# A change to a kernel

A Trainium2 kernel in raw Bass. Each change is traced through the code before it is run; then its result is given, and at the end why.

## The inputs

The reference program's inputs, by name, type and shape:

~~~text
x: float32 [6250, 64]
src: int32 [206250]
dst: int32 [206250]
edge_attr_64: float32 [206250, 64]
L0_gnn_u: float32 [16, 32]
L0_gnn_W1: float32 [128, 128]
L0_gnn_b1: float32 [128]
L0_gnn_W2: float32 [128, 128]
L0_gnn_b2: float32 [128]
L0_gnn_Wa: float32 [128, 224]
L0_gnn_ba: float32 [128]
L0_gnn_Wb: float32 [64, 128]
L0_gnn_bb: float32 [64]
~~~

## The kernel

This version passes the check below. Parts that the changes do not touch are left out, as marked.

~~~python
import concourse.bass as bass
from concourse import mybir
from contextlib import ExitStack
N, E, D, H, DU = 6250, 206250, 64, 128, 32
P = 128
TILE = 128
TPG = 4
GE = TILE * TPG
RING = 8
NG = -(-E // GE)
NT = NG * TPG
PAIRS = -(-NG // 2)
WIN = 64
GPP = 4
RB = -(-N // (P * 2)) * 2
NROWS = P * RB
RU = -(-N // P)
NKEPT = P * RU
RCH = 4
NCH = -(-RB // RCH)
HALVES = [(0, 7), (7, NCH)]
C = H + 1
SCRAP = N
GRING, GLEAD = 4, 3
NACC = 3
ZLEAD = 4
OLAG = 8
NSETS = 4
ZQ = 5
ZFIRST, ZMID = 9, 2
ZAFTER = (0, 1, 1, 1, 1, 1, 2, 2)
EPS = 1e-5
assert ZFIRST + ZMID + sum(ZAFTER) == ZQ * NSETS and NG <= P * GPP and N + P < NROWS and N + WIN <= NROWS
def chunk_rows(c0, c1):
    return RCH * c0, min(RCH * c1, RB)
def kept_rows(c0, c1):
    return RCH * c0, min(RCH * c1, RU)
LAST_SORTED = 370
NBIN = RU
LO = P
BA = 7
CAP = 4
OVER = 32
SLOTS = NBIN * CAP + OVER
PW = 2 * P
W = C + 1
BLOCK = 32
QLAG, VREAD, VBC, VMASK, VSUM, VLAG = 6, 7, 6, 7, 8, 5
ODD = 192
NS = ODD * TPG
PACK = 16
NPACK = NS // PACK
MAGIC = 12582912.0
PAIR = 2
UNITS = -(-NBIN // PAIR)
UNIT_RING = 2
def is_sorted(g):
    return 2 < g < LAST_SORTED and g % 2 == 1
def is_plain(g):
    return 0 <= g < NG and not is_sorted(g)
PLAIN = [g for g in range(NG) if is_plain(g)]
BINNED = [g for g in range(NG) if is_sorted(g)]
PLAIN_NO = {g: n for n, g in enumerate(PLAIN)}
BINNED_NO = {g: n for n, g in enumerate(BINNED)}
NH = len(BINNED)
BLOCKS = [BINNED[k:k + BLOCK] for k in range(0, NH, BLOCK)]
# ... lines 67 to 79 left out
SCATTER, SCATTERS = scatter_table()
def unit_steps():
    at = {}
    firsts = [block[-1] + VREAD + 2 for block in BLOCKS]
    for k in range(len(BLOCKS)):
        for q in range(UNITS):
            span = firsts[k + 1] - firsts[k] if k + 1 < len(BLOCKS) else UNITS
            even = 2 if span >= 2 * UNITS else 1
            s = firsts[k] + even * (span * q // (even * UNITS))
            at.setdefault(s, []).append((k, q))
    return at
UNITS_AT = unit_steps()
STEPS = max(max(UNITS_AT) + 2, NG + VSUM + 1)
CONSTS = 16
DERIVED = 8
XBB_STEP = 200
UNIT_NO = {kq: n for n, kq in enumerate(kq for s in sorted(UNITS_AT) for kq in UNITS_AT[s])}
def units_until(s):
    return sum(len(u) for at, u in UNITS_AT.items() if at <= s)
def arrived(m):
    order = sorted(UNIT_NO, key=UNIT_NO.get)[:m + 1]
    return sum(unit_bins(q)[1] for n, (_, q) in enumerate(order) if n % UNIT_RING == m % UNIT_RING)
def unit_bins(q):
    return PAIR * q, min(PAIR, NBIN - PAIR * q)
assert LO * NBIN == NKEPT >= N and P < SLOTS <= PW and NG + max(VSUM, VLAG) < STEPS and LAST_SORTED <= 2 * ODD
assert NBIN == BA * BA and PACK * BA <= P and NS % (4 * PACK) == 0 and max(len(u) for u in UNITS_AT.values()) == 1
def build(nc, x, src_cols, dst_cols, src_rows, dst_rows, ea, u, w1t, b1, w2t, b2, wat, ba, wbt, bb, out):
    f32, bf16, i32, u16 = mybir.dt.float32, mybir.dt.bfloat16, mybir.dt.int32, mybir.dt.uint16
    ALU = mybir.AluOpType
    ACT = mybir.ActivationFunctionType
    AX = mybir.AxisListType
    ds = bass.ds
    table = nc.dram_tensor("p_table", (NROWS, H), f32, kind="Internal").ap()
    sums = [nc.dram_tensor(f"sums{k}", (NROWS, C), f32, kind="Internal").ap() for k in range(NSETS)]
    rows_src = nc.dram_tensor("rows_src", (P * GPP, GE), u16, kind="Internal").ap()
    rows_dst = nc.dram_tensor("rows_dst", (P * GPP, GE), bf16, kind="Internal").ap()
    slots = nc.dram_tensor("slots", (NH, SLOTS, TPG * W), f32, kind="Internal").ap()
    ctx = ExitStack()
    with ctx:
        def sb(name, shape, dt):
            return ctx.enter_context(nc.sbuf_tensor(name, shape, dt))
        def sem(name):
            return ctx.enter_context(nc.semaphore(name))
# ... lines 123 to 130 left out
        RW = GPP * GE
        KC = RCH * C
# ... lines 133 to 135 left out
        SQ = RB * D
        regA = sb("regA", [P, max(2 * RW + SQ, o3)], f32)
        src_ri = regA[:, 0:RW].bitcast(i32).rearrange("p (b e) -> p b e", e=GE)
        dst_ri = regA[:, RW:2 * RW].bitcast(i32).rearrange("p (b e) -> p b e", e=GE)
        sq = regA[:, 2 * RW:2 * RW + SQ].rearrange("p (r f) -> p r f", f=D)
        far = regA[:, 2 * RW:2 * RW + RW // 2].bitcast(bf16)
        R = regA[:, 0:o1].rearrange("p (q e) -> p q e", q=RING)
        scat = regA[:, o1:o2].rearrange("p (s t c) -> p s t c", s=4, c=C)
        X = regA[:, o2:o3].rearrange("p (s t f) -> p s t f", s=GRING, f=H)
        SA = regA[:, 0:NACC * NSETS * KC].rearrange("p (s k c) -> p s k c", s=NACC, k=NSETS)
        regB = sb("regB", [P, max(RB * H, NBIN * C)], f32)
        p_sb = regB[:, 0:RB * H].rearrange("p (r f) -> p r f", f=H)
        acc = regB[:, 0:NBIN * C].rearrange("p (b c) -> p b c", c=C)
        WC = 4 * GE + 2 * TPG * PW + 4 * TPG * W + UNIT_RING * PAIR * TPG * (W + LO)
        regC = sb("regC", [P, WC], f32)
        def parts():
            at = [0]
            def take(width):
                at[0] += width
                assert at[0] <= WC
                return regC[:, at[0] - width:at[0]]
            return take
        take = parts()
        srcI = take(NT).bitcast(i32)
        quot = take(NS)
        A1 = take(NS * BA // 2).bitcast(bf16).rearrange("p (a c) -> p a c", c=BA)
        A2 = take(NS * BA // 2).bitcast(bf16).rearrange("p (a c) -> p a c", c=BA)
        spill = take(4 * PACK * BA).bitcast(bf16).rearrange("p (s a c) -> p s a c", s=2, a=4)
        take = parts()
        S = take(4 * GE).rearrange("p (s t e) -> p s t e", s=4, t=TPG)
        perm = take(2 * TPG * PW).rearrange("p (s t c) -> p s t c", s=2, t=TPG)
        slot_sb = take(4 * TPG * W).rearrange("p (s h t c) -> p s h t c", s=2, h=2, t=TPG)
        BR = take(UNIT_RING * PAIR * TPG * W).rearrange("p (s b t c) -> p s b t c", s=UNIT_RING, b=PAIR, t=TPG)
        oh2 = take(2 * PAIR * TPG * LO).rearrange("p (s b t c) -> p s b t c", s=2, b=PAIR, t=TPG)
        take = parts()
        s2 = take(KC)
        s1 = take(2 * KC).rearrange("p (k c) -> p k c", k=2)
        agg = take(2 * GE).rearrange("p (s r f) -> p s r f", s=2, f=H)
        aggT = take(2 * GE).rearrange("p (s e) -> p s e", s=2)
        zT = take(2 * GE).rearrange("p (s e) -> p s e", s=2)
        binF = sb("binF", [P, NS], f32)
        unitF = sb("unitF", [P, NS], f32)
        src16 = sb("src16", [P, GPP, GE], u16)
        dstR = sb("dstR", [P, GPP, GE], bf16)
        srcF = sb("srcF", [P, NT], f32)
        dB, sB = dstR, src16
        toscrap = sb("toscrap", [P, NT], f32)
        base = sb("base", [1, P * GPP], i32)
        L = sb("L", [P, RING, H], f32)
        h1 = sb("h1", [P, 2, GE], f32)
        h2 = sb("h2", [P, 2, TPG, W], f32)
        cnt = sb("cnt", [P, RING, TPG], f32)
        extra = sb("extra", [P, 2, TPG], f32)
        idx = sb("idx", [P, RING, TPG], i32)
        gidx = sb("gidx", [P, GRING, TPG], i32)
        A = sb("A", [P, 2, TPG, NBIN], bf16)
        rank = sb("rank", [P, 2, TPG], f32)
        over = sb("over", [P, 2, TPG], bf16)
        V = sb("V", [P, 2, W], f32)
        vS = sb("vS", [P, 2, TILE], f32)
        vcnt = sb("vcnt", [P, 2], f32)
        vextra = sb("vextra", [P, 2], f32)
        vidx = sb("vidx", [P, 4], i32)
        vscat = sb("vscat", [P, 2, C], f32)
        gext = sb("gext", [P, TPG], f32)
        gsc = sb("gsc", [P, 2, TPG], i32)
        prefix = sb("prefix", [P, P], bf16)
        bins = sb("bins", [P, NBIN], f32)
        ranks = sb("ranks", [P, CAP], f32)
        overs = sb("overs", [P, OVER], f32)
        lows = sb("lows", [P, PAIR, LO], f32)
        same = sb("same", [PACK * BA, PACK, BA], f32)
        row16 = sb("row16", [PACK * BA, PACK], bf16)
        full = sb("full", [PACK, 1], f32)
        over16 = sb("over16", [PACK, NPACK], f32)
        spilt = sb("spilt", [PACK * BA, NPACK], bf16)
        zeros = sb("zeros", [P, NROWS // P // ZQ * C], f32)
        ident = sb("ident", [P, P], f32)
        tri = sb("tri", [P, P], f32)
        onesf = sb("onesf", [P, P], f32)
        onesb = sb("onesb", [P, P], bf16)
        winrow = sb("winrow", [P, 1], f32)
        oh_row = sb("oh_row", [P, 1], f32)
        scrapc = sb("scrapc", [P, 1], f32)
        epsc = sb("epsc", [P, 1], f32)
        midc = sb("midc", [P, 4], f32)
        w1x = sb("w1x", [P, 2, H], f32)
        w2 = sb("w2", [H, H], f32)
        wax = sb("wax", [P, 2, H], f32)
        waa = sb("waa", [H, H], f32)
        wau = sb("wau", [DU, H], f32)
        wb = sb("wb", [H, D], f32)
        u0 = sb("u0", [DU, 1], f32)
        b1b = sb("b1b", [P, H], f32)
        b2b = sb("b2b", [P, H], f32)
        b2n = sb("b2n", [P, H], f32)
        b2c = sb("b2c", [H, 1], f32)
        bac = sb("bac", [H, 1], f32)
        biasz = sb("biasz", [H, 1], f32)
        bbb = sb("bbb", [P, D], f32)
        stat = sb("stat", [P, 5, RB], f32)
        viol = sb("viol", [P, 6], f32)
        mode = sb("mode", [1, 1], i32)
        rc = sb("rc", [P, 3, RCH], f32)
        bank = ctx.enter_context(nc.psum_tensor("bank", [P, 8, 512], f32))
        psRank = bank[:, 0, 0:TPG * NBIN]
        psOver = bank[:, 0, TPG * NBIN:TPG * NBIN + TPG]
        psVrow = bank[:, 0, 256:256 + TILE]
        psVsum = bank[:, 1, PAIR * C:(PAIR + 1) * C]
        psUnit = bank[:, 1, 0:PAIR * C]
        def psL1(s):
            return bank[:, 2 + s, :]
        def psL2(s):
            return bank[:, 4 + s, :]
        psSum = bank[:, 6:8, 0:2 * C]
        def psSlot(t):
            return bank[:, 6 + t % 2, 0:2 * W].rearrange("p (h c) -> p h c", h=2)
        def psZ(c):
            return bank[:, (2, 3, 6, 7)[c % 4], :]
        x_in = [sem(f"x_in{n}") for n in range(2)]
# ... lines 256 to 323 left out
        vextra_ready = sem("vextra_ready")
        vidx_ready = sem("vidx_ready")
        vsum_done = sem("vsum_done")
        vscat_ready = sem("vscat_ready")
        unit_in = [sem(f"unit_in{k}") for k in range(UNIT_RING)]
        oh2_ready = sem("oh2_ready")
# ... lines 330 to 355 left out
        def wait(eng, s, value):
            if value > 0:
                eng.wait_ge(s, value)
        def landed(eng, g, t):
            if (g, t) in SCATTER:
                k, n = SCATTER[g, t]
                eng.wait_ge(added[k], 16 * (n + 1))
        def summed(eng, g):
            if is_plain(g):
                eng.wait_ge(sum_done, PLAIN_NO[g] + 1)
            elif is_sorted(g):
                eng.wait_ge(slot_done, TPG * (BINNED_NO[g] + 1))
        @block.sync
        def _(sp):
# ... lines 370 to 383 left out
            def zero(k):
                q = k % ZQ
                sp.dma_start(sums[k // ZQ][q * NROWS // ZQ:(q + 1) * NROWS // ZQ, :].rearrange("(p b) c -> p (b c)", p=P), zeros[:, :]).then_inc(set_zeroed[k // ZQ], 16)
            def store_p(n):
                c0, c1 = HALVES[n]
                r0, r1 = kept_rows(c0, c1)
                sp.wait_ge(p_ready, c1)
                sp.dma_start(table_v[:, r0:r1, :], p_sb[:, r0:r1, :]).then_inc(table_stored, 16)
# ... lines 392 to 408 left out
            for s in range(STEPS):
# ... lines 410 to 436 left out
                if is_sorted(s - VREAD):
                    n = BINNED_NO[s - VREAD]
                    sp.wait_ge(slot_out[n % 2], 32 * (n // 2 + 1))
                    wait(sp, vsum_done, n - 1)
                    wait(sp, vidx_ready, n - 1)
                    sp.dma_start(V[:, n % 2, :], slots[n, SLOTS - OVER:SLOTS, :].rearrange("o (t c) -> (o t) c", t=TPG)).then_inc(v_in[n % 2], 16)
                for k, q in UNITS_AT.get(s, ()):
# ... lines 444 to 454 left out
            for k in range(NSETS):
                sp.wait_ge(added[k], 16 * SCATTERS[k])
            sums_v = [sums[k][0:NKEPT, :].rearrange("(p r) c -> p (r c)", p=P) for k in range(NSETS)]
            out_v = out[0:NKEPT, :].rearrange("(p r) f -> p r f", p=P)
            for c in range(NCH + OLAG):
# ... lines 460 to 471 left out
        def _(pool):
# ... lines 473 to 507 left out
            G = nc.gpsimd
            bstep = [0]
            def whole(ins):
                bstep[0] += 1
                ins.then_inc(bin_step, 1)
                pool.wait_ge(bin_step, bstep[0])
            def floored(to, of, by):
                whole(G.tensor_scalar(to, of, 1.0 / by, -(by - 1) / (2.0 * by), ALU.mult, ALU.add))
                whole(G.tensor_scalar(to, to, MAGIC, None, ALU.add))
                whole(G.tensor_scalar(to, to, MAGIC, None, ALU.subtract))
            pool.wait_ge(src_cols_in, 16)
            G.tensor_copy(srcF[:, :], srcI[:, :]).then_inc(srcF_ready, 1)
# ... lines 520 to 522 left out
            floored(quots, odd, NBIN)
            whole(G.tensor_scalar(quots, quots, -float(NBIN), None, ALU.mult))
            G.tensor_tensor(binF[:, :].rearrange("p (i t) -> p i t", t=TPG), quots, odd, ALU.add).then_inc(binF_ready, 1)
            pool.wait_ge(binF_ready, 1)
            floored(quot, binF[:, :], BA)
            G.tensor_scalar(unitF[:, :], quot, -float(BA), None, ALU.mult).then_inc(digits_ready, 1)
            pool.wait_ge(digits_ready, 1)
            G.tensor_tensor(unitF[:, :], unitF[:, :], binF[:, :], ALU.add).then_inc(digits_ready, 1)
            pool.wait_ge(b2_in, 16)
            G.tensor_scalar(b2n[:, :], b2b[:, :], -1.0, None, ALU.mult).then_inc(b2_ready, 1)
            pool.wait_ge(mode_ready, 1)
            pool.wait_ge(table_stored, 32)
            nought = pool.alloc_register("nought")
            bound = pool.alloc_register("bound")
            pool.wait_ge(zeroed, 1)
            pool.reg_load(nought, zeros[0:1, 0:1].bitcast(i32))
            pool.reg_add(bound, nought, NROWS - 1)
            last_row = pool.alloc_register("last_row")
            pool.reg_add(last_row, nought, NROWS - 1)
            def gather(n):
                s = n % GRING
                wait(pool, gathered[s], 16 * TPG * (n // GRING))
                wait(pool, l1_done, n - GRING + 1)
                nc.gpsimd.dma_start(gidx[:, s, :], dst_cols[:, TPG * n:TPG * (n + 1)]).then_inc(gidx_ready, 16)
                pool.wait_ge(gidx_ready, 16 * (n + 1))
                for t in range(TPG):
                    nc.gpsimd.indirect_dma_start(out=X[:, s, t, :], out_offset=None, in_=table,
                                                 in_offset=bass.IndirectOffsetOnAxis(ap=gidx[:, s, t:t + 1], axis=0), bounds_check=last_row).then_inc(gathered[s], 16)
            def general_masks(g, steps=[0]):
                n = BINNED_NO[g]
                def linked(ins):
                    steps[0] += 1
                    ins.then_inc(gstep, 1)
                    pool.wait_ge(gstep, steps[0])
                nc.gpsimd.dma_start(gB[:, :], rows_src[g].partition_broadcast(P)).then_inc(gB_in, 16)
                pool.wait_ge(gB_in, 16 * (n + 1))
                wait(pool, slot_done, TPG * (n - 1))
                for t in range(TPG):
                    col = srcF[:, TPG * g + t:TPG * g + t + 1]
                    linked(nc.gpsimd.tensor_scalar(gS[:, n % 2, t, :], gB[:, t * TILE:(t + 1) * TILE], col, None, ALU.is_equal))
                    linked(nc.gpsimd.tensor_tensor(gS[:, n % 2, t, :], gS[:, n % 2, t, :], tri[:, :], ALU.mult))
                w = TILE // 2
                linked(nc.gpsimd.tensor_tensor(gT[:, :, 0:w], gS[:, n % 2, :, 0:w], gS[:, n % 2, :, w:2 * w], ALU.add))
                while w > 1:
                    w //= 2
                    linked(nc.gpsimd.tensor_tensor(gT[:, :, 0:w], gT[:, :, 0:w], gT[:, :, w:2 * w], ALU.add))
                linked(nc.gpsimd.tensor_scalar(gext[:, :], gT[:, :, 0], 1.5, scrapc[:, :], ALU.is_gt, ALU.mult))
                for t in range(TPG):
                    linked(nc.gpsimd.tensor_scalar(gsc[:, n % 2, t:t + 1], gext[:, t:t + 1], srcF[:, TPG * g + t:TPG * g + t + 1], None, ALU.max))
                nc.gpsimd.sem_inc(gS_ready, 1)
            def scatter_all(g):
                n = BINNED_NO[g]
                pool.wait_ge(slot_ready, TPG * (n + 1))
                if g - 1 >= 0:
                    for k in range(NSETS):
                        before = sum(1 for (q, t), (kk, _) in SCATTER.items() if kk == k and (q < g if is_plain(q) else q + VLAG <= g))
                        wait(pool, added[k], 16 * before)
                for t in range(TPG):
                    nc.gpsimd.indirect_dma_start(out=sums[0], out_offset=bass.IndirectOffsetOnAxis(ap=gsc[:, n % 2, t:t + 1], axis=0),
                                                 in_=slot_sb[:, n % 2, 0, t, 0:C], in_offset=None, bounds_check=bound,
                                                 compute_op=ALU.add).then_inc(gadded, 16)
                    pool.wait_ge(gadded, 16 * (TPG * n + t + 1))
            def zeroed_before(g, t):
                k, n = SCATTER[g, t]
                if n == 0:
                    pool.wait_ge(set_zeroed[k], 16 * ZQ)
            def step(s, general):
                if general and 0 <= s + GLEAD < NG:
                    gather(s + GLEAD)
                if general and is_sorted(s + 2):
                    general_masks(s + 2)
                if s < 0:
                    return
                if is_sorted(s - VLAG):
                    g = s - VLAG
                    n = BINNED_NO[g]
                    k, before = SCATTER[g, 0]
                    wait(pool, added[k], 16 * before)
                    zeroed_before(g, 0)
                    pool.wait_ge(vidx_ready, n + 1)
                    pool.wait_ge(vscat_ready, n + 1)
                    nc.gpsimd.indirect_dma_start(out=sums[k], out_offset=bass.IndirectOffsetOnAxis(ap=vidx[:, n % 4:n % 4 + 1], axis=0),
                                                 in_=vscat[:, n % 2, :], in_offset=None, bounds_check=bound,
                                                 compute_op=ALU.add).then_inc(added[k], 16)
                if is_plain(s):
                    n = PLAIN_NO[s]
                    for t in range(TPG):
                        k, before = SCATTER[s, t]
                        wait(pool, added[k], 16 * before)
                        zeroed_before(s, t)
                        if t == 0:
                            pool.wait_ge(idx_ready, n + 1)
                            pool.wait_ge(scat_ready, n + 1)
                        nc.gpsimd.indirect_dma_start(out=sums[k], out_offset=bass.IndirectOffsetOnAxis(ap=idx[:, n % RING, t:t + 1], axis=0),
                                                     in_=scat[:, n % 4, t, :], in_offset=None, bounds_check=bound,
                                                     compute_op=ALU.add).then_inc(added[k], 16)
                if general and is_sorted(s):
                    scatter_all(s)
            general = pool.value_load(mode[0:1, 0:1], min_val=0, max_val=1)
            with pool.If(general == 0):
                for s in range(NG + VLAG):
                    step(s, False)
            with pool.If(general == 1):
                pool.wait_ge(rows_stored, 32)
                for s in range(-GLEAD, NG + VLAG):
                    step(s, True)
        @block.scalar
        def _(act):
            act.dma_start(b2b[:, :], b2.partition_broadcast(P)).then_inc(b2_in, 16)
            act.dma_start(srcI[:, :], src_cols).then_inc(src_cols_in, 16)
            act.wait_ge(consts, CONSTS + DERIVED)
            for q in range(2):
                act.dma_start(wax[q * D:(q + 1) * D, q, :], wat[0:D, :]).then_inc(wz_in, 16)
            act.dma_start(waa[:, :], wat[D:D + H, :]).then_inc(wz_in, 16)
            act.dma_start(wau[:, :], wat[D + H:D + H + DU, :]).then_inc(wz_in, 16)
            act.dma_start(wb[:, :], wbt).then_inc(wz_in, 16)
            with nc.allow_non_contiguous_dma("two columns of a float per partition"):
                act.dma_start(u0[:, :], u[0:1, :].rearrange("a k -> k a")).then_inc(wz_in, 16)
                act.dma_start(bac[:, :], ba.rearrange("(k a) -> k a", a=1)).then_inc(wz_in, 16)
                act.dma_start(b2c[:, :], b2.rearrange("(k a) -> k a", a=1)).then_inc(wz_in, 16)
            act.dma_start(bbb[:, :], bb.partition_broadcast(P)).then_inc(wz_in, 16)
            act.wait_ge(ln_centred, 1)
            (a0, a1), (a2, a3) = [chunk_rows(c0, c1) for c0, c1 in HALVES]
            nc.scalar.activation(sq[:, a0:a1, :], h_sb[:, a0:a1, :], ACT.Square).then_inc(ln_squared, 1)
            act.wait_ge(ln_centred, 2)
            nc.scalar.activation(sq[:, a2:a3, :], h_sb[:, a2:a3, :], ACT.Square).then_inc(ln_squared, 1)
            act.wait_ge(ln_var, 1)
            nc.scalar.activation(stat[:, 2, a0:a1], stat[:, 1, a0:a1], ACT.Sqrt, bias=epsc[:, :], scale=1.0 / D).then_inc(ln_std, 1)
            act.wait_ge(ln_var, 2)
            nc.scalar.activation(stat[:, 2, a2:a3], stat[:, 1, a2:a3], ACT.Sqrt, bias=epsc[:, :], scale=1.0 / D).then_inc(ln_std, 1)
            act.wait_ge(src_rows_in, 16)
            nc.scalar.activation(src16[:, :, :], src_ri, ACT.Copy).then_inc(src16_ready, 1)
            for c in range(NCH):
                act.wait_ge(hT_psum, c + 1)
                r0, r1 = chunk_rows(c, c + 1)
                q = (r1 - r0) // 2
                nc.scalar.activation(hT[:, c, 0:q, :], bank[:, c % 2, 0:q * P].rearrange("p (q e) -> p q e", e=P), ACT.Copy).then_inc(hT_ready, 1)
            act.wait_ge(dstR_ready, 1)
            act.wait_ge(zeroed, 4)
            nc.scalar.activation(far, dstR[:, :, :].rearrange("p b e -> p (b e)"), ACT.Abs, bias=midc[:, 0:1]).then_inc(act_step, 1)
            act.wait_ge(act_step, 1)
            nc.scalar.activation(far, far, ACT.Relu, bias=midc[:, 1:2], accum_out=viol[:, 1:2]).then_inc(far_ready, 1)
            act.wait_ge(tiles_psum, 1)
            nc.scalar.activation(over16[:, :], bank[0:PACK, 2, 0:NPACK], ACT.Relu, bias=midc[0:PACK, 2:3], accum_out=full[0:PACK, 0:1]).then_inc(full_ready, 1)
            act.wait_ge(far_ready, 1)
            act.wait_ge(srcF_ready, 1)
            act.wait_ge(consts, CONSTS + DERIVED)
            nc.scalar.activation(toscrap[:, :], srcF[:, :], ACT.Identity, bias=scrapc[:, :], scale=-1.0).then_inc(toscrap_ready, 1)
            act.wait_ge(zb_psum, 1)
            nc.scalar.activation(biasz[:, :], bank[:, 6, 0:1], ACT.Identity, bias=bac[:, :]).then_inc(biasz_ready, 1)
            def evac_slots(g, t):
                n = BINNED_NO[g]
                act.wait_ge(slot_done, TPG * n + t + 1)
                if t == 0:
                    wait(act, slot_out[n % 2], 32 * (n // 2))
                nc.scalar.activation(slot_sb[:, n % 2, :, t, :], psSlot(t), ACT.Copy).then_inc(slot_ready, 1)
            for s in range(STEPS):
                if s < NG:
                    act.wait_ge(l1_done, s + 1)
                    wait(act, l2_done, s - 1)
                    nc.scalar.activation(h1[:, s % 2, :], psL1(s % 2), ACT.Relu).then_inc(h1_ready, 1)
                g = s - 2
                if is_plain(g):
                    n = PLAIN_NO[g]
                    act.wait_ge(sum_done, n + 1)
                    if n >= 4:
                        for t in range(TPG):
                            landed(act, PLAIN[n - 4], t)
                    nc.scalar.activation(scat[:, n % 4, :, :].rearrange("p (a t) c -> p a (t c)", a=2), psSum, ACT.Copy).then_inc(scat_ready, 1)
                if is_sorted(g):
                    evac_slots(g, 0)
                    evac_slots(g, 1)
                g = s - 1
                if is_sorted(g):
                    summed(act, g - 2)
                    nc.scalar.activation(h2[:, g % 2, :, C], srcF[:, TPG * g:TPG * (g + 1)], ACT.Copy).then_inc(key_ready, 1)
                if is_sorted(s - 2):
                    evac_slots(s - 2, 2)
                    evac_slots(s - 2, 3)
                if is_sorted(s - VSUM):
                    n = BINNED_NO[s - VSUM]
                    act.wait_ge(vsum_done, n + 1)
                    if n >= 2:
                        landed(act, BINNED[n - 2], 0)
                    nc.scalar.activation(vscat[:, n % 2, :], psVsum, ACT.Copy).then_inc(vscat_ready, 1)
            for c in range(NCH + 2):
                if c < NCH:
                    act.wait_ge(wz_in, 16 * 9)
                    act.wait_ge(aggT_psum, c + 1)
                    if c >= 2:
                        act.wait_ge(z_psum, c - 1)
                    r0, r1 = kept_rows(c, c + 1)
                    w = (r1 - r0) * P
                    nc.scalar.activation(aggT[:, c % 2, 0:w], bank[:, c % 2, 0:w], ACT.Relu, bias=b2c[:, :]).then_inc(aggT_ready, 1)
                if 1 <= c <= NCH:
                    act.wait_ge(z_psum, c)
                    if c >= 3:
                        act.wait_ge(o_psum, c - 2)
                    r0, r1 = kept_rows(c - 1, c)
                    w = (r1 - r0) * P
                    nc.scalar.activation(zT[:, (c - 1) % 2, 0:w], psZ(c - 1)[:, 0:w], ACT.Relu, bias=biasz[:, :]).then_inc(z_ready, 1)
        @block.vector
        def _(dve):
            VE = nc.vector
            count = [0]
            def link(ins):
                count[0] += 1
                ins.then_inc(dve_step, 1)
                dve.wait_ge(dve_step, count[0])
            half = (WIN - 1) / 2
            VE.memset(zeros[:, :], 0.0).then_inc(zeroed, 1)
            VE.memset(epsc[:, :], EPS).then_inc(zeroed, 1)
            VE.memset(midc[:, 0:1], -half)
            VE.memset(midc[:, 1:2], -half - 0.5).then_inc(zeroed, 1)
            VE.memset(midc[:, 2:3], -float(NBIN * CAP + OVER))
            VE.memset(x_sb[:, RU:RB, :], 0.0)
            VE.memset(viol[:, :], 0.0).then_inc(zeroed, 1)
            for n, (c0, c1) in enumerate(HALVES):
                r0, r1 = chunk_rows(c0, c1)
                dve.wait_ge(x_in[n], 16)
                dve.wait_ge(zeroed, 4)
                link(VE.tensor_reduce(stat[:, 0, r0:r1], x_sb[:, r0:r1, :], axis=AX.X, op=ALU.add))
                link(VE.tensor_scalar(stat[:, 3, r0:r1], stat[:, 0, r0:r1], 1.0 / D, None, ALU.mult))
                VE.tensor_tensor(h_sb[:, r0:r1, :], x_sb[:, r0:r1, :], stat[:, 3, r0:r1].unsqueeze(2).broadcast_to([P, r1 - r0, D]), ALU.subtract).then_inc(ln_centred, 1)
            for n, (c0, c1) in enumerate(HALVES):
                r0, r1 = chunk_rows(c0, c1)
                dve.wait_ge(ln_squared, n + 1)
                VE.tensor_reduce(stat[:, 1, r0:r1], sq[:, r0:r1, :], axis=AX.X, op=ALU.add).then_inc(ln_var, 1)
            for n, (c0, c1) in enumerate(HALVES):
                r0, r1 = chunk_rows(c0, c1)
                dve.wait_ge(ln_std, n + 1)
                link(VE.reciprocal(stat[:, 4, r0:r1], stat[:, 2, r0:r1]))
                VE.scalar_tensor_tensor(out=h_sb[:, r0:r1, :], in0=h_sb[:, r0:r1, :], scalar=0.0, in1=stat[:, 4, r0:r1].unsqueeze(2).broadcast_to([P, r1 - r0, D]),
                                       op0=ALU.max, op1=ALU.mult).then_inc(h_ready, 1)
            dve.wait_ge(dst_rows_in, 16)
            VE.tensor_tensor(dstR[:, :, :], dst_ri, dst_ri[:, :, 0:1].broadcast_to([P, GPP, GE]), ALU.subtract).then_inc(dstR_ready, 1)
            dve.wait_ge(w1_in, 48)
            for c in range(NCH):
                dve.wait_ge(p_psum, c + 1)
                r0, r1 = chunk_rows(c, c + 1)
                VE.tensor_tensor(p_sb[:, r0:r1, :], bank[:, 2 + c % 2, 0:(r1 - r0) * H].rearrange("p (r f) -> p r f", f=H),
                                b1b[:, :].unsqueeze(1).broadcast_to([P, r1 - r0, H]), ALU.add).then_inc(p_ready, 1)
                if c >= NCH - BA:
                    dve.wait_ge(digits_ready, 1)
                    VE.tensor_scalar(A2[:, :, c - NCH + BA], quot, float(c - NCH + BA), None, ALU.is_equal).then_inc(A12_ready, 1)
            dve.wait_ge(consts, CONSTS + DERIVED)
            dve.wait_ge(digits_ready, 2)
            for c in range(BA):
                VE.tensor_scalar(A1[:, :, c], unitF[:, :], float(c), None, ALU.is_equal).then_inc(A12_ready, 1)
            wide = PACK * BA
            for k in range(NPACK // 4):
                dve.wait_ge(spill_psum, k + 1)
                wait(dve, spilt_ready, k - 1)
                VE.scalar_tensor_tensor(out=spill[0:wide, k % 2, :, :], in0=bank[0:wide, 4 + k % 2, 0:4 * wide].rearrange("p (a c) -> p a c", c=wide), scalar=float(CAP),
                                       in1=same[:, :, :].rearrange("p a c -> p (a c)").unsqueeze(1).broadcast_to([wide, 4, wide]), op0=ALU.max, op1=ALU.mult).then_inc(spill_ready, 1)
                dve.wait_ge(spill_ready, k + 1)
                with nc.allow_low_precision("whole numbers up to 156"):
                    VE.tensor_reduce(spilt[:, 4 * k:4 * k + 4], spill[0:wide, k % 2, :, :], axis=AX.X, op=ALU.add).then_inc(spilt_ready, 1)
            dve.wait_ge(viol_sum, 1)
            link(VE.tensor_scalar(viol[:, 2:3], bank[:, 7, 0:1], 0.0, None, ALU.is_gt))
            VE.tensor_copy(mode[0:1, 0:1], viol[0:1, 2:3]).then_inc(mode_ready, 1)
            link(VE.scalar_tensor_tensor(out=oh_row[:, :], in0=viol[:, 2:3], scalar=-1e6, in1=winrow[:, :], op0=ALU.mult, op1=ALU.add))
# ... lines 785 to 791 left out
            def add_unit(k, q):
                m = UNIT_NO[k, q]
                b, nb = unit_bins(q)
                summed_bins = psUnit[:, 0:nb * C].rearrange("p (b c) -> p b c", c=C)
                dve.wait_ge(unit_done, m + 1)
                if k == 0:
                    VE.tensor_copy(acc[:, b:b + nb, :], summed_bins).then_inc(acc_ready, 1)
                else:
                    dve.wait_ge(acc_ready, UNIT_NO[k - 1, q] + 1)
                    VE.tensor_tensor(acc[:, b:b + nb, :], acc[:, b:b + nb, :], summed_bins, ALU.add).then_inc(acc_ready, 1)
            for s in range(-3, STEPS + 1):
# ... lines 803 to 807 left out
                g = s + 1
                if 0 <= g < NG:
                    dve.wait_ge(dB_in[g % 4], 16 * (g // 4 + 1))
                    wait(dve, l1_done, g - RING + 1)
                    VE.tensor_scalar(R[D:P, g % RING, :], dB[D:P, g % 4, :], oh_row[D:P, :], None, ALU.is_equal).then_inc(oh_ready, 1)
                if is_sorted(g):
                    n = BINNED_NO[g]
                    ranked = psRank.rearrange("p (t b) -> p t b", t=TPG)
                    if is_sorted(s - VMASK):
                        dve.wait_ge(vrow_done, BINNED_NO[s - VMASK] + 1)
                    dve.wait_ge(rank_done, n + 1)
                    VE.tensor_reduce(rank[:, n % 2, :], ranked, axis=AX.X, op=ALU.max).then_inc(rank_ready, 1)
                    wait(dve, slot_done, TPG * (n - 1))
                    VE.tensor_tensor(perm[:, n % 2, :, 0:NBIN * CAP].rearrange("p t (b j) -> p t b j", j=CAP), ranked.unsqueeze(3).broadcast_to([P, TPG, NBIN, CAP]),
                                     ranks[:, :].unsqueeze(1).unsqueeze(1).broadcast_to([P, TPG, NBIN, CAP]), ALU.is_equal).then_inc(perm_ready, 1)
                    dve.wait_ge(rank_ready, n + 1)
                    VE.tensor_scalar(over[:, n % 2, :], rank[:, n % 2, :], 64.0 + CAP - 0.5, None, ALU.is_gt).then_inc(over_ready, 1)
                if is_sorted(s - VMASK):
                    n = BINNED_NO[s - VMASK]
                    dve.wait_ge(vrow_done, n + 1)
                    if is_sorted(s + 1):
                        dve.wait_ge(rank_done, BINNED_NO[s + 1] + 1)
                    wait(dve, vsum_done, n - 1)
                    VE.scalar_tensor_tensor(out=vS[:, n % 2, :], in0=psVrow, scalar=V[:, n % 2, C:W], in1=tri[:, :],
                                            op0=ALU.is_equal, op1=ALU.mult, accum_out=vcnt[:, n % 2:n % 2 + 1]).then_inc(vmask_ready, 1)
                if is_sorted(s + 3):
                    n = BINNED_NO[s + 3]
                    wait(dve, rank_done, n - 1)
                    VE.tensor_tensor(A[:, n % 2, :, :], binF[:, TPG * ((s + 3) // 2):TPG * ((s + 3) // 2 + 1)].unsqueeze(2).broadcast_to([P, TPG, NBIN]),
                                     bins[:, :].unsqueeze(1).broadcast_to([P, TPG, NBIN]), ALU.is_equal).then_inc(A_ready, 1)
                if is_plain(g):
                    n = PLAIN_NO[g]
                    dve.wait_ge(sB_in[n % 4], 16 * (n // 4 + 1))
                    wait(dve, sum_done, n - 3)
                    for t in range(TPG):
                        mask = VE.scalar_tensor_tensor(out=S[:, n % 4, t, :], in0=sB[:, n % 4, t * TILE:(t + 1) * TILE], scalar=srcF[:, TPG * g + t:TPG * g + t + 1],
                                                       in1=tri[:, :], op0=ALU.is_equal, op1=ALU.mult, accum_out=cnt[:, n % RING, t:t + 1])
                    mask.then_inc(mask_ready, 1)
                if is_plain(s):
                    n = PLAIN_NO[s]
                    dve.wait_ge(mask_ready, n + 1)
                    wait(dve, idx_ready, n - 1)
                    VE.scalar_tensor_tensor(out=extra[:, n % 2, :], in0=cnt[:, n % RING, :], scalar=1.5, in1=toscrap[:, TPG * s:TPG * (s + 1)],
                                            op0=ALU.is_gt, op1=ALU.mult).then_inc(extra_ready, 1)
                if is_plain(s - 1):
                    n = PLAIN_NO[s - 1]
                    dve.wait_ge(extra_ready, n + 1)
                    wait(dve, scat_ready, n - 3)
                    VE.tensor_tensor(idx[:, n % RING, :], extra[:, n % 2, :], srcF[:, TPG * (s - 1):TPG * s], ALU.add).then_inc(idx_ready, 1)
                if is_sorted(s - VMASK):
                    n = BINNED_NO[s - VMASK]
                    dve.wait_ge(vmask_ready, n + 1)
                    VE.scalar_tensor_tensor(out=vextra[:, n % 2:n % 2 + 1], in0=vcnt[:, n % 2:n % 2 + 1], scalar=1.5, in1=scrapc[:, :],
                                            op0=ALU.is_gt, op1=ALU.mult).then_inc(vextra_ready, 1)
                    dve.wait_ge(vextra_ready, n + 1)
                    wait(dve, vscat_ready, n - 1)
                    VE.tensor_tensor(vidx[:, n % 4:n % 4 + 1], vextra[:, n % 2:n % 2 + 1], V[:, n % 2, C:W], ALU.max).then_inc(vidx_ready, 1)
                for k, q in UNITS_AT.get(s - 1, ()):
                    add_unit(k, q)
                g = s - 1
                if 0 <= g < NG:
                    dve.wait_ge(l2_done, g + 1)
                    summed(dve, g - 2)
                    VE.tensor_tensor(h2[:, g % 2, :, 0:H], psL2(g % 2).rearrange("p (t f) -> p t f", t=TPG), b2n[:, :].unsqueeze(1).broadcast_to([P, TPG, H]), ALU.max).then_inc(h2_ready, 1)
                for k, q in UNITS_AT.get(s + 1, ()):
                    m, rows = UNIT_NO[k, q], CAP * len(BLOCKS[k])
                    b, nb = unit_bins(q)
                    dve.wait_ge(unit_in[m % UNIT_RING], 16 * arrived(m))
                    wait(dve, unit_done, m - 1)
                    for i in range(nb):
                        made = VE.scalar_tensor_tensor(out=oh2[0:rows, m % 2, i, :, :], in0=BR[0:rows, m % UNIT_RING, i, :, C:W].broadcast_to([rows, TPG, LO]), scalar=-float(b),
                                                       in1=lows[0:rows, i, :].unsqueeze(1).broadcast_to([rows, TPG, LO]), op0=ALU.add, op1=ALU.is_equal)
                    made.then_inc(oh2_ready, 1)
                if s == XBB_STEP:
                    dve.wait_ge(wz_in, 16 * 9)
                    VE.tensor_tensor(x_sb[:, :, :], x_sb[:, :, :], bbb[:, :].unsqueeze(1).broadcast_to([P, RB, D]), ALU.add).then_inc(xbb_ready, 1)
            dve.wait_ge(xbb_ready, 1)
            for c in range(NCH + 3):
                if c < NCH:
                    s = c % NACC
                    dve.wait_ge(acc_in[s], 16 * NSETS * (c // NACC + 1))
                    r0, r1 = kept_rows(c, c + 1)
                    m = r1 - r0
                    link(VE.tensor_tensor(s1[:, :, 0:m * C], SA[:, s, 0:2, 0:m * C], SA[:, s, 2:4, 0:m * C], ALU.add))
                    link(VE.tensor_tensor(s2[:, 0:m * C], s1[:, 0, 0:m * C], s1[:, 1, 0:m * C], ALU.add))
                    VE.tensor_tensor(s2[:, 0:m * C], s2[:, 0:m * C], acc[:, r0:r1, :].rearrange("p r c -> p (r c)"), ALU.add).then_inc(s2_done, 1)
                    dve.wait_ge(s2_done, c + 1)
                    s1v = s2[:, 0:m * C].rearrange("p (r c) -> p r c", c=C)
                    VE.tensor_scalar(rc[:, 2, 0:m], s1v[:, :, H], 0.5, None, ALU.is_lt)
                    link(VE.tensor_scalar(rc[:, 0, 0:m], s1v[:, :, H], 1e-30, None, ALU.subtract))
                    link(VE.reciprocal(rc[:, 1, 0:m], rc[:, 0, 0:m]))
                    wait(dve, aggT_psum, c - 1)
                    for r in range(m):
                        made = VE.tensor_scalar(agg[:, c % 2, r, :], s1v[:, r, 0:H], rc[:, 2, r:r + 1], rc[:, 1, r:r + 1], ALU.add, ALU.mult)
                    made.then_inc(agg_ready, 1)
                    dve.wait_ge(agg_ready, c + 1)
                if c >= 3:
                    n = c - 3
                    dve.wait_ge(o_psum, n + 1)
                    r0, r1 = kept_rows(n, n + 1)
                    VE.tensor_tensor(o_sb[:, r0:r1, :], bank[:, 4 + n % 2, 0:(r1 - r0) * D].rearrange("p (r f) -> p r f", f=D),
                                    x_sb[:, r0:r1, :], ALU.add).then_inc(o_ready, 1)
        @block.tensor
        def _(pe):
            T = nc.tensor
            pe.wait_ge(consts, CONSTS + DERIVED)
            pe.wait_ge(w1_in, 48)
            for c in range(NCH + 1):
                if c < NCH:
                    for n, (c0, _) in enumerate(HALVES):
                        if c == c0:
                            pe.wait_ge(h_ready, n + 1)
                    if c >= 2:
# ... lines 921 to 956 left out
            def free_sums(g):
                if is_plain(g):
                    pe.wait_ge(scat_ready, PLAIN_NO[g] + 1)
                elif is_sorted(g):
                    pe.wait_ge(slot_ready, TPG * (BINNED_NO[g] + 1))
            def free_row(s):
                wait(pe, vmask_ready, sum(1 for g in BINNED if g <= s - VBC - 1))
            def bin_tile(g, t, general):
                n = BINNED_NO[g]
# ... lines 966 to 983 left out
            def add_up(k, q, general):
                m, rows = UNIT_NO[k, q], CAP * len(BLOCKS[k])
                nb = unit_bins(q)[1]
                pe.wait_ge(oh2_ready, m + 1)
                wait(pe, acc_ready, m)
                for i in range(nb):
                    for t in range(TPG):
                        last = T.matmul(psUnit[:, i * C:(i + 1) * C], oh2[0:rows, m % 2, i, t, :] if not general else zeros[0:rows, 0:LO],
                                        BR[0:rows, m % UNIT_RING, i, t, 0:C], start=t == 0, stop=t == TPG - 1)
                last.then_inc(unit_done, 1)
            def step(s, general):
# ... lines 995 to 1029 left out
                if is_sorted(s - VBC):
                    n = BINNED_NO[s - VBC]
                    pe.wait_ge(v_in[n % 2], 16 * (n // 2 + 1))
                    free_row(s)
                    wait(pe, overslot_ready, sum(1 for g in BINNED if g <= s))
                    T.matmul(psVrow, V[:, n % 2, C:W].broadcast_to([P, P]), ident[:, :], start=True, stop=True).then_inc(vrow_done, 1)
                if is_sorted(s + 2):
# ... lines 1037 to 1048 left out
                if is_sorted(s - VSUM):
                    n = BINNED_NO[s - VSUM]
                    pe.wait_ge(vmask_ready, n + 1)
                    wait(pe, vscat_ready, n)
                    wait(pe, acc_ready, units_until(s - 1))
                    T.matmul(psVsum, vS[:, n % 2, :] if not general else zeros[:, 0:P], V[:, n % 2, 0:C], start=True, stop=True).then_inc(vsum_done, 1)
                for k, q in UNITS_AT.get(s, ()):
                    wait(pe, vscat_ready, sum(1 for g in BINNED if g <= s - VSUM))
                    add_up(k, q, general)
            general = pe.value_load(mode[0:1, 0:1], min_val=0, max_val=1)
# ... lines 1059 to 1064 left out
            def z_of_h(n):
                if n < NCH:
                    r0, r1 = chunk_rows(n, n + 1)
                    w, q = (r1 - r0) * P, (r1 - r0) // 2
                    for s in range(min(2, RU - r0)):
                        z_half = psZ(n)[:, 0:w].rearrange("p (q s e) -> p q s e", q=q, s=2)[:, :, s, :]
                        T.matmul(z_half, wax[:, s, :], hT[:, n, 0:q, :], start=s == 0, stop=False)
            pe.wait_ge(scat_ready, len(PLAIN))
            pe.wait_ge(slot_ready, TPG * NH)
            pe.wait_ge(vscat_ready, NH)
            pe.wait_ge(vmask_ready, NH)
            pe.wait_ge(acc_ready, len(UNIT_NO))
# ... lines 1077 to 1103 left out
def kernel(x, src, dst, edge_attr_64, L0_gnn_u, L0_gnn_W1, L0_gnn_b1, L0_gnn_W2, L0_gnn_b2, L0_gnn_Wa, L0_gnn_ba, L0_gnn_Wb, L0_gnn_bb):
# ... lines 1105 to 1107 left out
    def pad(a, n, fill):
        a = np.asarray(a)
        return np.concatenate([a, np.full((n - a.shape[0],) + a.shape[1:], fill, a.dtype)])
# ... lines 1111 to 1132 left out
    for name, a in arrays.items():
        args[name] = nc.dram_tensor(f"in_{name}", a.shape, mybir.dt.from_np(a.dtype), kind="ExternalInput").ap()
    out = nc.dram_tensor("out", (NROWS, D), mybir.dt.float32, kind="ExternalOutput").ap()
# ... lines 1136 to 1139 left out
~~~

## The check

Each version is built for the chip and then run in the instruction-level simulator with its race detector on. The run must end, and the outputs must be finite and agree with the reference within bounds. A version can fail by a data race, a semaphore race, a deadlock, NaN or inf, wrong values, a read of memory that it has not written, or a refusal by the build. The simulator fills memory that was never written with NaN and refuses most reads of bytes that still belong to an earlier tile.

## Change 1, to the kernel above

~~~diff
--- before.py
+++ after.py
@@ -195,8 +195,8 @@
         vS = sb("vS", [P, 2, TILE], f32)
         vcnt = sb("vcnt", [P, 2], f32)
         vextra = sb("vextra", [P, 2], f32)
-        vidx = sb("vidx", [P, 4], i32)
-        vscat = sb("vscat", [P, 2, C], f32)
+        vidx = sb("vidx", [P, 6], i32)
+        vscat = sb("vscat", [P, 4, C], f32)
         gext = sb("gext", [P, TPG], f32)
         gsc = sb("gsc", [P, 2, TPG], i32)
         prefix = sb("prefix", [P, P], bf16)
@@ -601,8 +601,8 @@
                     zeroed_before(g, 0)
                     pool.wait_ge(vidx_ready, n + 1)
                     pool.wait_ge(vscat_ready, n + 1)
-                    nc.gpsimd.indirect_dma_start(out=sums[k], out_offset=bass.IndirectOffsetOnAxis(ap=vidx[:, n % 4:n % 4 + 1], axis=0),
-                                                 in_=vscat[:, n % 2, :], in_offset=None, bounds_check=bound,
+                    nc.gpsimd.indirect_dma_start(out=sums[k], out_offset=bass.IndirectOffsetOnAxis(ap=vidx[:, n % 6:n % 6 + 1], axis=0),
+                                                 in_=vscat[:, n % 4, :], in_offset=None, bounds_check=bound,
                                                  compute_op=ALU.add).then_inc(added[k], 16)
                 if is_plain(s):
                     n = PLAIN_NO[s]
@@ -702,9 +702,9 @@
                 if is_sorted(s - VSUM):
                     n = BINNED_NO[s - VSUM]
                     act.wait_ge(vsum_done, n + 1)
-                    if n >= 2:
-                        landed(act, BINNED[n - 2], 0)
-                    nc.scalar.activation(vscat[:, n % 2, :], psVsum, ACT.Copy).then_inc(vscat_ready, 1)
+                    if n >= 4:
+                        landed(act, BINNED[n - 4], 0)
+                    nc.scalar.activation(vscat[:, n % 4, :], psVsum, ACT.Copy).then_inc(vscat_ready, 1)
             for c in range(NCH + 2):
                 if c < NCH:
                     act.wait_ge(wz_in, 16 * 9)
@@ -861,7 +861,7 @@
                                             op0=ALU.is_gt, op1=ALU.mult).then_inc(vextra_ready, 1)
                     dve.wait_ge(vextra_ready, n + 1)
                     wait(dve, vscat_ready, n - 1)
-                    VE.tensor_tensor(vidx[:, n % 4:n % 4 + 1], vextra[:, n % 2:n % 2 + 1], V[:, n % 2, C:W], ALU.max).then_inc(vidx_ready, 1)
+                    VE.tensor_tensor(vidx[:, n % 6:n % 6 + 1], vextra[:, n % 2:n % 2 + 1], V[:, n % 2, C:W], ALU.max).then_inc(vidx_ready, 1)
                 for k, q in UNITS_AT.get(s - 1, ()):
                     add_unit(k, q)
                 g = s - 1
~~~

### Trace

1. The diff, in order.
 - Allocation: `vidx` grows from [P, 4] to [P, 6] i32, and `vscat` from [P, 2, C] to [P, 4, C] f32.
 - GpSimd `step`: the side scatter takes offsets from `vidx` slot `n % 6` and data from `vscat` slot `n % 4`. Semaphores `vidx_ready`, `vscat_ready` and `added[k]` are unchanged.
 - ScalarE: the guard becomes `if n >= 4: landed(act, BINNED[n - 4], 0)`, and the copy of `psVsum` goes to `vscat[:, n % 4, :]`.
 - VectorE: the `ALU.max` result goes to `vidx` slot `n % 6`. Its wait `wait(dve, vscat_ready, n - 1)` is untouched.

2. Space. C = 129, so `vscat` grows by 2·129·4 = 1032 B and `vidx` by 8 B, 1040 B per partition in all.
 - The regions: regA is 8208·4 = 32832 if o1, o2, o3 are the ends of R, `scat` and X (those lines are left out). regB is 6400·4 = 25600. WC = 2048 + 2048 + 2080 + 4128 = 10304 words, 41216 B. Together they make 99648.
 - The other printed tensors: `binF`/`unitF` 6144, `src16`/`dstR` 8192, `srcF`/`toscrap` 12896, `base` 2048, L/h1/h2 12352, `zeros` 5160, weights and biases about 5650, `V` through the old `vscat` 3128, and the rest about 6700. The running total is about 161.7 kB.
 - Left-out lines hold `x_sb`, `h_sb`, `hT`, `o_sb`, `gB`, `gS` and `gT`. By shape, `x_sb` and `h_sb` are 12800 each and `hT` is 13 chunks of 1024 B, 13312, giving about 200.7 kB. If the g buffers are separate they add about 6 kB, giving about 206.8 kB.
 - The Trainium skill's SBUF page gives about 208 KiB usable, 212992 B. An extra 1040 B fits under that estimate, but the exact total cannot be formed. A separate `o_sb` of 12800 would already have broken the passing kernel, so it must share storage.

3. Does `vscat` get overwritten while a scatter still reads it? ScalarE writes n = 0, 1, 2, 3 into slots 0 to 3 with no landed wait, and no earlier reader exists. At n = 4 the slot is 0. `landed(act, BINNED[0], 0)` reads `k, n = SCATTER[g, t]` and executes `eng.wait_ge(added[k], 16 * (n + 1))`, which covers the scatter that read slot 0. At n = 5 the slot is 1 and BINNED[1] is awaited. A middle trip, n = 90, has slot 2 and previous user 86, which is BINNED[n - 4]. BINNED holds the odd g from 3 to 369, so NH = 184. The last n = 183 uses slot 3, last used by 179, and 179 is awaited. Distance and modulus are both 4.

4. Can the `added[k]` value awaited be reached by a different scatter? Each scatter on set k first executes `wait(pool, added[k], 16 * before)`, so all its predecessors on that set have finished. Increments of `added[k]` therefore come from one transfer at a time, and 16·(n+1) means the named one has landed in full. The table builder is left out, but its entries feed both sides exactly as named here. The DMA page says that an intermediate count tells nothing about which bytes landed; this wait is for the full multiple of 16.

5. Is the offset slot of `vidx` safe, given that its VectorE wait did not change? At n the slot was last used by n-6. `wait(dve, vscat_ready, n - 1)` means n-1 ScalarE copies are complete, the newest being index n-2. Before issuing copy n-2, ScalarE waited for landed BINNED[(n-2)-4] = BINNED[n-6]. For n = 6: `vscat_ready` ≥ 5, copy index 4 is done, and that copy followed the landing of scatter 0, the reader of slot 0. For n = 7: ≥ 6, copy 5, scatter 1, slot 1. For n = 100: ≥ 99, copy 98, scatter 94; 100 % 6 = 4 = 94 % 6. For n = 183: copy 181, scatter 177; both are slot 3. Below n = 6 every slot is new. Six slots is exactly what this chain covers; a ring of four would have failed under the looser landed wait.

6. Do reader and writers pick the same slot? VectorE writes `vidx[:, n % 6:n % 6 + 1]` and GpSimd reads the same expression after `vidx_ready` ≥ n+1. ScalarE writes `vscat[:, n % 4, :]` and GpSimd reads `vscat[:, n % 4, :]` after `vscat_ready` ≥ n+1. In all three places n is `BINNED_NO` of the tile being handled (s-VSUM, s-VMASK, s-VLAG). No use of either buffer with an old modulus remains in the printed lines, and the stretches left out of `step` on TensorE have no evident reason to touch them.

7. What else leaned on the stronger landed wait through `vscat_ready`?
 - PSUM `psVsum`: TensorE executes `wait(pe, vscat_ready, n)` before writing sum n, so copy n-1 has read the bank. That needs only the copy, not the landing.
 - Bank 1 against units: `add_up` is preceded by a `vscat_ready` wait for the copies due, and `psVsum` is preceded by `acc_ready`. Both are counts of engine work, unaffected.
 - `V`: reload n waits for `vsum_done` and `vidx_ready` of n-1, meaning use n-2 finished. No scatter reads `V`.
 - `vextra`: slot n % 2 was last read by the `vidx` operation n-2 on VectorE. Before `vextra` n is written, VectorE waits on `vmask_ready` n+1, and mask n needs V n through `vrow_done` and `v_in`. Load n was issued after `vidx_ready` ≥ n-1, which is operation n-2 complete.
 - Plain `scat` and `idx`: they use `landed(act, PLAIN[n - 4], t)` and `scat_ready` n-3, a chain of its own over RING = 8: copy n-4 implies scatter n-8 landed.

8. DRAM and the tail: could a looser ScalarE let anything read `sums` early? SyncE executes `sp.wait_ge(added[k], 16 * SCATTERS[k])` for every set before the tail, so all scatters finish first. Two accumulates into one set remain ordered by GpSimd's own wait. In the general branch `scatter_all` also takes its waits on GpSimd alone.

9. Could a cycle appear? Every altered wait asks for an earlier event: BINNED[n-4] instead of BINNED[n-2]. No wait was added or raised, so no new dependency closes a loop.

10. Operand legality: one `vidx` column is [P, 1] at a 4-byte multiple. A `vscat` slot starts at a multiple of 516 B, and an fp32 operand needs a multiple of 4. The data row stays 129 contiguous floats.

11. Weighing. The riskiest new access is VectorE's write of `vidx` slot n % 6 while scatter n-6 might still read its offsets. It is closed by `wait(dve, vscat_ready, n - 1)` together with `landed(act, BINNED[n - 4], 0)`, with no shortfall. Values are unchanged. The residual doubt is the left-out allocations against 1040 B more. The forecast is a pass.

Verdict before the run: it passes the check (chance of passing: 95 in 100).

### Result

The version passed the check. It also gave the right result on a Trainium2 chip.

## Why change 1 passed

A near version failed with a data race:

~~~text
RaceCondition: Single-core race (core 0)
WRITE(vidx) without proper synchronization with prior op READ(vidx) that updates added0 to 96, but this WRITE only waited on added0 >= 80.
Prior Instruction I-9731 :  PL DMACopy wait:S[vscat_ready]>=1 out=[dt.float32@sums0_set:[[129, 6400], [1, 129]]] in=[dt.float32@vscat_set:[[516, 128], [1, 129]], dt.int32@vidx_set:[[4, 128], [1, 1]], R[Pool_bound]] queue=qPoolDynamic mode=Copy oob_is_err=True cce_op=AluOpType.add single_packet=False ant_dge_precooked=False  update:S[added0]+=16
[cut]
~~~

From that version to this one:

~~~diff
--- before.py
+++ after.py
@@ -196,5 +196,5 @@
         vcnt = sb("vcnt", [P, 2], f32)
         vextra = sb("vextra", [P, 2], f32)
-        vidx = sb("vidx", [P, 4], i32)
+        vidx = sb("vidx", [P, 6], i32)
         vscat = sb("vscat", [P, 4, C], f32)
         gext = sb("gext", [P, TPG], f32)
@@ -602,5 +602,5 @@
                     pool.wait_ge(vidx_ready, n + 1)
                     pool.wait_ge(vscat_ready, n + 1)
-                    nc.gpsimd.indirect_dma_start(out=sums[k], out_offset=bass.IndirectOffsetOnAxis(ap=vidx[:, n % 4:n % 4 + 1], axis=0),
+                    nc.gpsimd.indirect_dma_start(out=sums[k], out_offset=bass.IndirectOffsetOnAxis(ap=vidx[:, n % 6:n % 6 + 1], axis=0),
                                                  in_=vscat[:, n % 4, :], in_offset=None, bounds_check=bound,
                                                  compute_op=ALU.add).then_inc(added[k], 16)
@@ -862,5 +862,5 @@
                     dve.wait_ge(vextra_ready, n + 1)
                     wait(dve, vscat_ready, n - 1)
-                    VE.tensor_tensor(vidx[:, n % 4:n % 4 + 1], vextra[:, n % 2:n % 2 + 1], V[:, n % 2, C:W], ALU.max).then_inc(vidx_ready, 1)
+                    VE.tensor_tensor(vidx[:, n % 6:n % 6 + 1], vextra[:, n % 2:n % 2 + 1], V[:, n % 2, C:W], ALU.max).then_inc(vidx_ready, 1)
                 for k, q in UNITS_AT.get(s - 1, ()):
                     add_unit(k, q)
~~~

The riskiest place is VectorE's write of the `vidx` column for binned tile n while an earlier scatter may still be reading its offsets there. `wait(dve, vscat_ready, n - 1)` proves that copy n-2 is done. ScalarE ran that copy only after `landed(act, BINNED[n - 4], 0)` with its own n, so scatter n-6 has landed. Hence `n % 6` is safe. In the original kernel the landed distance was 2, which proved scatter n-4 and fitted `n % 4`.

The near version kept four `vidx` columns with the looser landed wait. Its message names the read by I-9731, which waits for `S[vscat_ready]>=1`; by `pool.wait_ge(vscat_ready, n + 1)` that is scatter 0, in column 0. The conflicting write is likely n = 4: its `vscat_ready >= 3` proves only copy 2, which has no landed wait. The message says that the write was covered to `added0 >= 80`, while the read finishes at 96, one 16-step short.

`vscat` itself is safe because its ring of four matches its landed distance of four. The deciding rule, that the ring may be no shorter than the distance back to the newest scatter proven landed, follows from the code. The DMA page supplies the basis: only the full completion count shows that a DMA is done.

The trace in hindsight. Step 5 decided it: it followed `vscat_ready` back through the ScalarE copy to the landing of scatter n-6, and it said that a ring of four would have failed, which the near version's message bears out. Recounted, n = 6 reaches copy 4 and scatter 0, n = 100 reaches copy 98 and scatter 94, and n = 183 reaches copy 181 and scatter 177, in columns 0, 4 and 3. Step 2 rested on left-out allocations and on a guess that `o_sb` shares storage; the pass settles that 1040 B more fits, but not how `o_sb` is placed. Step 4 leaned on the left-out scatter table, and step 6 on left-out TensorE lines. The pass raised no fault there.

To carry over. When a ring is lengthened and its landed wait relaxed, follow every other buffer that the same DMA reads. Check that the completion its writer inherits through intermediate semaphores still reaches back no further than that buffer's own ring length.
